# A change to a kernel

A Trainium2 kernel in raw Bass. Each change is traced through the code before it is run; then its result is given, and at the end why.

## The inputs

The reference program's inputs, by name, type and shape:

~~~text
x: float32 [8, 128, 256]
ctx_2048: float32 [8, 128, 256]
L0_attn_ln_w: float32 [256]
L0_attn_ln_b: float32 [256]
L0_attn_in_proj_w: float32 [1288, 256]
L0_attn_dt_bias: float32 [8]
L0_attn_A_log: float32 [8]
L0_attn_Dp: float32 [8]
L0_attn_norm_w: float32 [512]
L0_attn_out_proj_w: float32 [256, 512]
L0_attn_fc1_w: float32 [1024, 256]
L0_attn_fc1_b: float32 [1024]
L0_attn_fc2_w: float32 [256, 1024]
L0_attn_fc2_b: float32 [256]
L0_xattn_wq: float32 [256, 2048]
L0_xattn_wk: float32 [256, 512]
L0_xattn_wv: float32 [256, 512]
L0_xattn_wo: float32 [2048, 256]
L0_xattn_wk_ctx: float32 [256, 512]
L0_xattn_wv_ctx: float32 [256, 512]
L0_xattn_q_norm_w: float32 [128]
L0_xattn_k_norm_w: float32 [128]
L0_ffn_w_router: float32 [8, 256]
L0_ffn_wg: float32 [8, 640, 256]
L0_ffn_wu: float32 [8, 640, 256]
L0_ffn_wd: float32 [8, 256, 640]
L0_ffn_sg: float32 [2, 640, 256]
L0_ffn_su: float32 [2, 640, 256]
L0_ffn_sd: float32 [2, 256, 640]
~~~

## The kernel

This version passes the check below. Parts that the changes do not touch are left out, as marked.

~~~python
from contextlib import ExitStack
import numpy as np
import concourse.bass as bass
from concourse import mybir
ALU = mybir.AluOpType
ACT = mybir.ActivationFunctionType
AX_X = mybir.AxisListType.X
F32 = mybir.dt.float32
F32R = mybir.dt.float32r
U32 = mybir.dt.uint32
I32 = mybir.dt.int32
P = 128
BATCH, SEQ, DM = 8, 128, 256
TOK = BATCH * SEQ
KT = DM // P
HALF = 512
D_IN, HD, NH, NG = 512, 64, 8, 2
REP = NH // NG
PAIRS = NH // 2
INTER = 1024
IT1 = INTER // P
LN_EPS = 1e-5
AH, KVH, AD = 16, 4, 128
AREP = AH // KVH
MT = 2
NS = BATCH * KVH
N1, N2, N3 = NS - 3, NS - 2, NS - 1
LAST = BATCH - 1
QW = AREP * AD
MW = MT * P
RMS_EPS = 1e-6
E, NSH, FI = 8, 2, 640
NE = E + NSH
IT = FI // P
BLK = 256
NBLK = (2 * TOK + E * (BLK - 1)) // BLK
RAW_BX, RAW_DT, RAW = 1024, 1536, 1664
Z0, C0, BX0, DT0, WIN = 0, 512, 1024, 1280, 1408
Z_T, C_T = 4, 4
def products(pe, out, lhs, rhs, first, last):
    (lh, ll), (rh, rl) = lhs, rhs
# ... lines 42 to 47 stand in the diff
    turn = eng.alloc_register(name)
    eng.reg_mov(turn, first)
    return turn
def pool_wait(pool, sem, value, turn, step=1):
    if isinstance(value, int):
        pool.wait_ge(sem, value)
    else:
        pool.wait_ge(sem, turn)
        pool.reg_add(turn, turn, step)
def decoder_layer(nc, a, out):
    with ExitStack() as whole:
        dram = lambda name: a[name]
        def scope(ctx):
            sb = lambda name, shape, dt=F32, side=None: ctx.enter_context(nc.sbuf_tensor(name, shape, dt, side=side))
            ps = lambda name, shape: ctx.enter_context(nc.psum_tensor(name, shape, F32))
            given = []
            def sem(name):
                given.append(nc.alloc_semaphore(name=name))
                return given[-1]
            def give_back():
                if given:
                    nc.clear_and_free_semaphores(given)
                    nc.all_engine_barrier()
            ctx.callback(give_back)
            return sb, ps, sem
        sb, ps, sem = scope(whole)
        ident = sb("ident", [P, P])
        x_tok = sb("x_tok", [P, BATCH, DM])
        acc = sb("acc", [P, BATCH, DM])
        s_const = sem("s_const")
        wr = sb("wr", [P, KT, E])
        rank = sb("rank", [P, E])
        s_router = sem("s_router")
        s_zero = sem("s_zero")
        xs = nc.dram_tensor("rows_in", (NBLK * BLK, DM), F32, kind="Internal").ap()
        ys = nc.dram_tensor("rows_out", (NBLK * BLK, DM), F32, kind="Internal").ap()
        with ExitStack() as both:
            at = Attention(scope(both), nc, a, ident, x_tok, s_zero, xs)
            state_space_layer(nc, a, scope, ident, x_tok, acc, s_const, at, wr, rank, s_router)
        experts(nc, a, scope, ident, x_tok, acc, wr, rank, s_router, xs, ys, s_zero, out)
class Region:
    def __init__(self, tile):
        self.tile, self.used = tile, 0
    def take(self, *shape, dt=F32):
        n = int(np.prod(shape))
        t = self.tile[:, self.used:self.used + n]
        if dt != self.tile.dtype:
            t = t.bitcast(dt)
        self.used += n
        if len(shape) == 1:
            return t
        dims = ("a", "b", "c", "d")[:len(shape)]
        return t.rearrange(f"p ({' '.join(dims)}) -> p {' '.join(dims)}", **dict(zip(dims[1:], shape[1:])))
class Attention:
    def __init__(self, ctx, nc, a, eye, x_tok, s_zero, xs):
        self.sb, self.ps, self.sem = ctx
        self.nc, self.a, self.eye, self.x_tok, self.s_zero, self.xs = nc, a, eye, x_tok, s_zero, xs
        self.turn = {}
        self.under_h = self.sb("under_h", [P, 2 * KT * (TOK + WIN)], F32R)
        r = Region(self.under_h)
        self.h_hi, self.h_lo = r.take(KT, TOK, dt=F32R), r.take(KT, TOK, dt=F32R)
        self.win_hi, self.win_lo = r.take(KT, WIN, dt=F32R), r.take(KT, WIN, dt=F32R)
        r = Region(self.under_h)
        self.qT_hi, self.qT_lo = r.take(KVH, QW, dt=F32R), r.take(KVH, QW, dt=F32R)
        self.kT_hi, self.kT_lo = r.take(KVH, MW, dt=F32R), r.take(KVH, MW, dt=F32R)
        self.v_hi, self.v_lo = r.take(KVH, 2, AD, dt=F32R), r.take(KVH, 2, AD, dt=F32R)
        self.xT_hi, self.xT_lo = r.take(2, KT, P, dt=F32R), r.take(2, KT, P, dt=F32R)
        self.oT_hi = r.take(QW, dt=F32R)
        self.under_dt = self.sb("under_dt", [P, NH * P + PAIRS * DM + 2 * P + 2 * BATCH * NH + 2 * PAIRS])
        r = Region(self.under_dt)
        self.tri, self.wout, self.upper, self.lower = r.take(NH, P), r.take(PAIRS, DM), r.take(P), r.take(P)
        self.dt, self.dta = r.take(BATCH, NH), r.take(BATCH, NH)
        self.d_col, self.nw_col = r.take(2, PAIRS // 2), r.take(2, PAIRS // 2)
        r = Region(self.under_dt)
        self.prob, self.zero = r.take(2, AREP, MW), r.take(DM)
        self.small = [self.sb(n, [P, AREP]) for n in ("mx", "nb", "den", "rec")]
        self.mx, self.nb, self.den, self.rec = self.small
    def place(self):
        sb = lambda name, shape, dt=F32: self.sb(name, shape, dt, side="right")
        self.wq_hi = sb("wq_hi", [P, KT, KVH, AREP * AD], F32R)
# ... lines 128 to 137 left out
        self.ident = sb("ident_r", [P, P], F32R)
# ... lines 139 to 153 left out
    def place_over_pairs(self):
# ... lines 155 to 159 left out
        self.bx, self.b_ss = two[3][:, 0, :], two[3][:, 1, :]
        self.b_q, self.b_kv, self.b_p, self.b_s = two[0][:, 0, :], two[0][:, 1, :], two[1], two[2]
        self.b_o, self.b_w = two[3][:, 0, :], two[3][:, 1, :]
        self.a_const, self.a_xcur, self.a_ctx, self.a_xt, self.a_xhi, self.a_xlo = [
            self.sem(n) for n in ("a_const", "a_xcur", "a_ctx", "a_xt", "a_xhi", "a_xlo")]
        self.a_pj, self.a_qs, self.a_kvs, self.a_sqr, self.a_ss, self.a_sse = [
            self.sem(n) for n in ("a_pj", "a_qs", "a_kvs", "a_sqr", "a_ss", "a_sse")]
# ... lines 167 to 178 left out
    def x_bank(self, b):
        return self.b_kv if isinstance(b, int) and b == 0 else self.b_p[:, 0, :]
# ... lines 181 to 191 left out
    def project_banks(self, m):
        return (self.b_p[:, 0, :], self.b_p[:, 1, :]) if isinstance(m, int) and m == 1 else (self.b_q, self.b_kv)
    def pe_project(self, pe, b, g, m):
        b_q, b_kv = self.project_banks(m)
# ... lines 196 to 204 left out
        for k in range(KT):
            products(pe, b_q[:, :], (self.xT_hi[:, 0, k, :], self.xT_lo[:, 0, k, :]),
                     (self.wq_hi[:, k, g, :], self.wq_lo[:, k, g, :]), k == 0, k == KT - 1)
# ... lines 208 to 212 left out
    def pe_turn_qk(self, pe, m):
# ... lines 214 to 221 left out
        for h in range(AREP):
            pe.transpose(self.b_q[:, h * P:(h + 1) * P], self.q_r[:, h, :], self.eye[:, :])
# ... lines 224 to 226 left out
    def pe_scores(self, pe, g, n):
# ... lines 228 to 230 left out
        for h in range(AREP):
# ... lines 232 to 235 left out
            mm = pe.matmul(own, self.ident[:, :], self.mask[:, :], start=False, stop=True)
            if h % 2:
                mm.then_inc(self.a_s, 1)
    def pe_turn_p(self, pe, g, n, xt):
# ... lines 240 to 243 left out
        for t in range(MT):
            for h in range(AREP):
                mm = pe.transpose(self.b_p[:, t, h * P:(h + 1) * P], self.prob[:, g % 2, h, t * P:(t + 1) * P],
                                  self.eye[:, :])
        mm.then_inc(self.a_pt, 1)
    def pe_values(self, pe, g, n):
# ... lines 250 to 252 left out
        for t in range(MT):
            mm = products(pe, self.b_o[:, :], (self.v_hi[:, g, 1 - t, :], self.v_lo[:, g, 1 - t, :]),
# ... lines 255 to 290 left out
    def act_copies(self, act, g, m):
        c = g % 2
        b_q, b_kv = self.project_banks(m)
# ... lines 294 to 297 left out
        act.activation(self.q_s[:, c, :, :].rearrange("p h d -> p (h d)"), b_q[:, :], ACT.Copy).then_inc(self.a_qs, 1)
# ... lines 299 to 309 left out
    def act_qk(self, act, g, m):
        act.wait_ge(self.a_qt, m + 1)
        act.activation(self.qT_hi[:, g, :], self.b_q[:, :], ACT.Copy).then_inc(self.a_qhi, 1)
# ... lines 313 to 333 left out
    def act_p(self, act, n):
        act.wait_ge(self.a_pt, n + 1)
        act.wait_ge(self.a_pv, n)
        act.activation(self.pT_hi[:, :, :], self.b_p[:, :, :], ACT.Copy).then_inc(self.a_phi, 1)
    def act_o(self, act, n):
        act.wait_ge(self.a_pv, n + 1)
        act.wait_ge(self.a_wo, n)
        act.activation(self.oT_hi[:, :], self.b_o[:, :], ACT.Copy).then_inc(self.a_ohi, 1)
# ... lines 342 to 385 left out
    def dve_qk(self, dve, g, m):
        dve.wait_ge(self.a_qhi, m + 1)
        dve.tensor_tensor(self.qT_lo[:, g, :], self.b_q[:, :], self.qT_hi[:, g, :].bitcast(F32),
# ... lines 389 to 444 left out
    def dve_p(self, dve, n):
        dve.wait_ge(self.a_phi, n + 1)
        dve.tensor_tensor(self.pT_lo[:, :, :], self.b_p[:, :, :], self.pT_hi[:, :, :].bitcast(F32),
                          ALU.subtract).then_inc(self.a_plo, 1)
    def dve_o(self, dve, n):
        dve.wait_ge(self.a_ohi, n + 1)
        dve.tensor_tensor(self.oT_lo[:, :], self.b_o[:, :], self.oT_hi[:, :].bitcast(F32),
# ... lines 452 to 505 left out
        tail(eng)
    def pe_tail(self, pe):
        self.pe_turn_qk(pe, N2)
        self.pe_scores(pe, 1, N1)
        self.pe_out(pe, LAST - 1, 3, N1 - 2)
        self.pe_turn_p(pe, 0, N1 - 1, None)
        self.pe_scores(pe, 2, N2)
        self.pe_values(pe, 0, N1 - 1)
        self.pe_turn_qk(pe, N3)
        self.pe_turn_p(pe, 1, N1, None)
        self.pe_out(pe, LAST, 0, N1 - 1)
        self.pe_scores(pe, 3, N3)
        self.pe_values(pe, 1, N1)
        self.pe_turn_p(pe, 2, N2, None)
        self.pe_out(pe, LAST, 1, N1)
        self.pe_values(pe, 2, N2)
        self.pe_turn_p(pe, 3, N3, None)
        self.pe_out(pe, LAST, 2, N2)
        self.pe_values(pe, 3, N3)
        self.pe_out(pe, LAST, 3, N3)
    def act_tail(self, act):
        self.act_o(act, N1 - 2)
        self.act_qk(act, 2, N2)
        self.act_exp(act, 1, N1)
        self.act_p(act, N1 - 1)
        self.act_k(act, 3, N3)
        self.act_exp(act, 2, N2)
        self.act_o(act, N1 - 1)
        self.act_qk(act, 3, N3)
        self.act_p(act, N1)
        self.act_exp(act, 3, N3)
        self.act_o(act, N1)
        self.act_p(act, N2)
        self.act_o(act, N2)
        self.act_p(act, N3)
        self.act_o(act, N3)
    def dve_tails(self, dve):
        self.dve_rotate(dve, 3, N3)
        self.dve_o(dve, N1 - 2)
        self.dve_max(dve, 1, N1)
        self.dve_qk(dve, 2, N2)
        self.dve_v(dve, 3, N3)
        self.dve_squares(dve, 3, N3)
        self.dve_rec(dve, N1)
        self.dve_p(dve, N1 - 1)
        self.dve_max(dve, 2, N2)
        self.dve_tail(dve, LAST - 1)
        self.dve_rec(dve, N2)
        self.dve_o(dve, N1 - 1)
        self.dve_qk(dve, 3, N3)
        self.dve_p(dve, N1)
        self.dve_max(dve, 3, N3)
        self.dve_tail2(dve, LAST - 1)
        self.dve_o(dve, N1)
        self.dve_rec(dve, N3)
        self.dve_p(dve, N2)
        self.dve_o(dve, N2)
        self.dve_p(dve, N3)
        self.dve_o(dve, N3)
        self.dve_tail(dve, LAST)
        self.dve_tail2(dve, LAST)
    def pool_tail(self, pool):
        for g in range(1, KVH):
            self.pool_step(pool, LAST, g, False, True)
    def sp_program(self, sp):
        a, wo_raw = self.a, self.wo_raw
        def context(b):
            sp.wait_ge(self.a_xt, b)
            sp.dma_start(self.c_cur[:, None, :], a["ctx"][bass.ds(b, 1)].rearrange("b s d -> s b d")
                         ).then_inc(self.a_ctx, 16)
        def out_weights(g):
            sp.dma_start(wo_raw[:, :, :], a["wo"].rearrange("(h p) n -> p h n", p=P)
                         [:, g * AREP:(g + 1) * AREP, :]).then_inc(self.w_o, 16)
        out_weights(0)
        sp.wait_ge(self.a_const, 2)
        sp.dma_start(self.xs.rearrange("(p r) d -> p r d", p=P),
                     self.zero[:, None, :].broadcast_to([P, NBLK * BLK // P, DM])).then_inc(self.s_zero, 16)
        context(1)
        for g in range(1, KVH):
            sp.wait_ge(self.w_olo, g)
# ... lines 586 to 593 stand in the diff
        self.over_batches(dve, self.dve_step, self.dve_tails)
    def pool_program(self, pool):
        mv, ve, mh, r1 = self.mv, self.ve, self.mh, self.r1
        pool.memset(self.zero[:, :], 0.0).then_inc(self.a_const, 1)
        pool.wait_ge(self.a_const, 2)
        for name, first in (("ss", KVH + 3), ("rec", KVH + 1), ("xt", 2), ("mv", 1)):
            self.turn[name] = counter(pool, f"attn_{name}_turn", first)
        self.over_batches(pool, self.pool_step, self.pool_tail)
        pool.wait_ge(self.a_mv, BATCH)
        pool.tensor_scalar(ve[:, :], mv[:, 1:2], 1.0, LN_EPS, ALU.mult, ALU.add).then_inc(self.a_ve, 1)
        pool.wait_ge(self.a_ve, BATCH)
        pool.tensor_tensor(r1[:, :], ve[:, :], mh[:, 0:1], ALU.pow).then_inc(self.a_r1, 1)
def state_space_layer(nc, a, scope, ident, x_tok, acc, s_const, aw, wr, rank, s_router):
    with ExitStack() as layer:
        sb, ps, sem = scope(layer)
        h_hi, h_lo, win_hi, win_lo = aw.h_hi, aw.h_lo, aw.win_hi, aw.win_lo
        dt, dta, wout, d_col, nw_col = aw.dt, aw.dta, aw.wout, aw.d_col, aw.nw_col
        upper, lower, tri = aw.upper, aw.lower, aw.tri
        s_wout = sem("s_wout")
        s_norm_w = sem("s_norm_w")
        with ExitStack() as part:
            sb, ps, sem = scope(part)
            win_raw = sb("win_raw", [P, KT, RAW])
            fc1_raw = sb("fc1_raw", [P, KT, INTER])
            fc2_raw = sb("fc2_raw", [P, IT1, DM])
            fc1_hi = sb("fc1_hi", [P, KT, INTER], F32R)
            fc1_lo = sb("fc1_lo", [P, KT, INTER], F32R)
            fc2_hi = sb("fc2_hi", [P, IT1, DM], F32R)
            fc2_lo = sb("fc2_lo", [P, IT1, DM], F32R)
            g_f = sb("g_f", [P, 2, HALF])
            g_hi = sb("g_hi", [P, IT1, HALF], F32R)
            g_lo = sb("g_lo", [P, IT1, HALF], F32R)
            stats = sb("stats", [P, BATCH, 6])
            mv = sb("mv", [P, BATCH, 2])
            veps = sb("veps", [P, BATCH])
            rstd = sb("rstd", [P, BATCH])
            mhalf = sb("mhalf", [P, BATCH])
            xhat = sb("xhat", [P, BATCH, DM])
            h_f = sb("h_f", [P, KT, TOK])
            x2b = sb("x2b", [P, BATCH, DM])
            fc2_bias = sb("fc2_bias", [P, DM])
            lnw = sb("lnw", [P, KT])
            lnb = sb("lnb", [P, KT])
            fc1b = sb("fc1b", [P, IT1])
            dtb = sb("dtb", [NH, 1])
            alog = sb("alog", [P, BATCH, NH])
            dt_row = sb("dt_row", [NH, TOK])
            sp_x = sb("sp_x", [P, BATCH, NH])
            sp_abs = sb("sp_abs", [P, BATCH, NH])
            sp_e = sb("sp_e", [P, BATCH, NH])
            sp_u = sb("sp_u", [P, BATCH, NH])
            sp_ln = sb("sp_ln", [P, BATCH, NH])
            sp_d = sb("sp_d", [P, BATCH, NH])
            sp_r = sb("sp_r", [P, BATCH, NH])
            sp_t = sb("sp_t", [P, BATCH, NH])
            sp_s = sb("sp_s", [P, BATCH, NH])
            ea = sb("ea", [P, BATCH, NH])
            bank = [ps(f"bank{i}", [P, 512]) for i in range(8)]
            s_xq = [sem(f"s_xq{q}") for q in range(4)]
            s_small = sem("s_small")
            s_ident = sem("s_ident")
            s_ln = sem("s_ln")
            s_fc1 = [sem(f"s_fc1_{k}") for k in range(KT)]
            s_fc2 = sem("s_fc2")
            s_win = sem("s_win")
            s_fc2b = sem("s_fc2b")
            stats_ready = sem("stats_ready")
            mv_ready = sem("mv_ready")
            veps_ready = sem("veps_ready")
            mhalf_ready = sem("mhalf_ready")
            rstd_ready = sem("rstd_ready")
            xhat_ready = sem("xhat_ready")
            hT_ready = sem("hT_ready")
            hf_ready = sem("hf_ready")
            hhi_ready = sem("hhi_ready")
            hlo_ready = sem("hlo_ready")
            fc1hi_ready = sem("fc1hi_ready")
            fc1lo_ready = sem("fc1lo_ready")
            fc2hi_ready = sem("fc2hi_ready")
            fc2lo_ready = sem("fc2lo_ready")
# ... lines 674 to 705 left out
            with nc.Block() as block:
                @block.sync
                def _(sp_):
# ... lines 709 to 734 left out
                def _(act):
                    act.dma_start(ident[:, :], a["ident"]).then_inc(s_ident, 16)
# ... lines 737 to 789 left out
                def _(pool):
# ... lines 791 to 805 left out
                def _(dve):
# ... lines 807 to 912 left out
                def _(pe):
                    def turn_half(half):
                        for g in (2 * half, 2 * half + 1):
                            pe.wait_ge(xhat_ready, 2 * g + 2)
                            for k in range(KT):
                                for b in range(2):
                                    mm = pe.transpose(bank[(2 * g + k) % 4][:, b * P:(b + 1) * P],
                                                      xhat[:, 2 * g + b, k * P:(k + 1) * P], ident[:, :])
# ... lines 921 to 949 left out
                    def dt_turned():
                        pe.wait_ge(dtrow_ready, 2)
                        pe.wait_ge(gf_ready, 2 * IT1 - 1)
                        for b in range(BATCH):
                            pe.transpose(bank[2][:, b * NH:(b + 1) * NH], dt_row[:, b * P:(b + 1) * P],
                                         ident[0:NH, 0:NH]).then_inc(dtT_ready, 1)
# ... lines 956 to 986 left out
        with ExitStack() as part:
# ... lines 988 to 991 left out
            with ExitStack() as pairs:
                over, _, _ = scope(pairs)
# ... lines 994 to 1013 left out
            bz, bc, bb, bx, b_out, b_ss = aw.bz, aw.bc, aw.bb, aw.bx, aw.b_out, aw.b_ss
# ... lines 1015 to 1022 left out
            def chunk(c, j):
                pick = lambda t: t[:, :, bass.ds(j, 1), :].rearrange("p k g n -> p k (g n)")
                if c == 0:
                    return pick(wq_raw), pick(aw.wq_hi), pick(aw.wq_lo)
# ... lines 1027 to 1035 left out
            with nc.Block() as block:
                @block.sync
                def _(sp):
# ... lines 1039 to 1052 left out
                def _(pool):
# ... lines 1054 to 1110 left out
                def _(act):
# ... lines 1112 to 1116 left out
                    def copies(j):
# ... lines 1118 to 1121 left out
                        act.activation(bx_t[:, :, :], two(bx[:, :]), ACT.Copy).then_inc(m_x, 1)
# ... lines 1123 to 1162 left out
                def _(dve):
# ... lines 1164 to 1169 left out
                    def keep_x(n):
                        dve.wait_ge(m_xt, n + 1)
                        dve.wait_ge(m_y, n)
                        dve.tensor_copy(x_s[:, :], bx[:, 0:P]).then_inc(m_xs, 1)
# ... lines 1174 to 1244 left out
                                             ALU.mult).then_inc(w_tab, 1)
                    dve.scalar_tensor_tensor(aw.sk[:, :], sin[:, :], root, kwr[:, :], ALU.mult,
                                             ALU.mult).then_inc(w_tab, 1)
                    dve.tensor_scalar(aw.kw_col[:, :], aw.kw_raw[:, :], root, None, ALU.mult).then_inc(w_tab, 1)
                    dve.tensor_copy(aw.mask[:, :], mask_raw[:, P:MT * P]).then_inc(w_tab, 1)
                    dve.tensor_copy(aw.ident[:, :], ident[:, :]).then_inc(w_tab, 1)
                    over_pairs(dve, step)
                    dve.wait_ge(w_lo, BATCH)
                    aw.dve_rotate(dve, 0, 0)
                    aw.dve_squares(dve, 0, 0)
                    norm_stats(BATCH - 1)
                    aw.dve_v(dve, 0, 0)
                    norm(BATCH - 1)
                    aw.dve_rotate(dve, 1, 1)
                    aw.dve_squares(dve, 1, 1)
                    aw.dve_v(dve, 1, 1)
                    aw.dve_qk(dve, 0, 0)
                    aw.dve_program(dve)
                @block.tensor
                def _(pe):
                    def project(j, dst, col, tiles):
                        tok = bass.ds(j * TW, TW)
                        for i in range(tiles):
                            w = slice(col + i * P, col + (i + 1) * P)
                            for k in range(KT):
                                mm = products(pe, dst[:, i * TW:(i + 1) * TW], (win_hi[:, k, w], win_lo[:, k, w]),
                                              (h_hi[:, k, tok], h_lo[:, k, tok]), k == 0, k == KT - 1)
                        return mm
                    def project_z(j):
                        pe.wait_ge(m_dec, j * 2 + 1)
                        for q in range(2):
                            project(j, bz[:, q, :], Z0 + 2 * q * P, 2).then_inc(m_zp, 1)
                    def project_cbx(j):
                        pe.wait_ge(m_xs, j * 2)
                        project(j, bx[:, :], BX0, 2).then_inc(m_xp, 1)
                        pe.wait_ge(m_w, j * 2)
                        for q in range(2):
                            project(j, bc[:, q, :], C0 + 2 * q * P, 2).then_inc(m_cp, 1)
                    def sums(n, sz_):
                        pe.wait_ge(m_tri, n)
                        pe.wait_ge(m_dec, n)
                        pe.wait_ge(m_sz, sz_)
                        for q in range(2):
                            mm = pe.matmul(bz[:, q, :], lower[:, :],
                                           tri[:, 4 * q:4 * q + 4, :].rearrange("p h l -> p (h l)"),
                                           start=True, stop=True)
                        mm.then_inc(m_seg, 1)
                    def b_dot_c(j, c):
                        n = j * 2 + c
                        tk = slice(c * P, (c + 1) * P)
                        pe.wait_ge(m_x, j + 1)
                        pe.wait_ge(m_c, j * 2 + 2)
                        pe.wait_ge(m_w, n)
                        for r in range(REP):
                            for g in range(NG):
                                rows = slice(g * HD, (g + 1) * HD)
                                mm = pe.matmul(bc[:, g, r * P:(r + 1) * P], bx_t[rows, 0, tk], c_t[rows, r, tk],
                                               start=True, stop=True)
                        mm.then_inc(m_g, 1)
                        pe.wait_ge(m_xs, n)
                        pe.transpose(bx[:, 0:P], bx_t[:, 1, tk], ident[:, :]).then_inc(m_xt, 1)
                    def step(j, c, first, last):
                        n = j * 2 + c
                        if c and not last:
                            sums(n + 1, j * 2 + 2)
                        pe.wait_ge(m_w, n + 1)
                        pe.wait_ge(m_ti, n * 10 + 7)
                        pe.wait_ge(m_xs, n + 1)
                        pe.wait_ge(m_yd, n)
                        for g in range(NG):
                            rows = slice(g * HD, (g + 1) * HD)
                            mm = pe.matmul(bb[rows, :], x_s[:, rows],
                                           wts[:, g * REP:(g + 1) * REP, :].rearrange("p r l -> p (r l)"),
                                           start=True, stop=True)
                        mm.then_inc(m_y, 1)
                        if c == 0:
                            sums(n + 1, j * 2 + 2)
                            b_dot_c(j, 1)
                        elif not last:
                            project_cbx(j + 1)
# ... lines 1325 to 1330 stand in the diff
                            mm = pe.matmul(b_out[:, 0:DM], yg[:, i, :], wout[:, i, :], start=(i == 0),
                                           stop=(i == PAIRS - 1))
                        mm.then_inc(m_out, 1)
                        if c and not last:
                            b_dot_c(j + 1, 0)
                        if last and not c:
                            pe.wait_ge(m_x1, 1)
                            pe.wait_ge(w_small, 16 * 9)
                            pe.wait_ge(m_dec, BATCH)
                            aw.pe_x(pe, 0, None, x_tok[:, 0, :])
                        pe.wait_ge(m_sqs, n + 1)
                        pe.wait_ge(m_ve, n)
                        pe.matmul(b_ss[:, 0:2], sqs[:, :], ones[:, :], start=True, stop=True).then_inc(m_ss, 1)
                        if c and not last:
                            project_z(j + 1)
                    sums(0, 0)
                    project_cbx(0)
                    b_dot_c(0, 0)
                    project_z(0)
                    over_pairs(pe, step)
                    pe.wait_ge(m_w, BATCH)
# ... lines 1352 to 1358 stand in the diff
def before_on_bank(u):
    def banks(v):
        return (2 * (v % 2), 2 * (v % 2) + 1) if shared(v // IT) else (v % 4,)
    for v in range(u - 1, -1, -1):
        if set(banks(v)) & set(banks(u)):
            return v
    return -1
def shared(q):
    return q < 2 or q >= 2 + NBLK
def weights_of(q):
    return 0 if q < 2 else min(q - 1, NBLK + 1)
def outputs_before(q):
    return sum(4 if shared(g) else 2 for g in range(q))
def experts(nc, a, scope, ident, x_tok, accm, wr, rank, s_router, xs, ys, s_zero, out):
    NG_ = NBLK + 4
    LASTW = NBLK + 1
    ROOTS = ((0, 4), (4, 6), (6, 8))
    with ExitStack() as layer:
        sb, ps, sem = scope(layer)
        x_hi = sb("x_hi", [P, KT, TOK], F32R)
        x_lo = sb("x_lo", [P, KT, TOK], F32R)
        x_f = sb("x_f", [P, KT, TOK])
        gu_raw = [sb(f"gu_raw{i}", [P, 2, KT, FI]) for i in range(2)]
        dn_raw = [sb(f"dn_raw{i}", [P, IT, DM]) for i in range(2)]
        gu_hi = [sb(f"gu_hi{i}", [P, 2, KT, FI], F32R) for i in range(2)]
        gu_lo = [sb(f"gu_lo{i}", [P, 2, KT, FI], F32R) for i in range(2)]
        dn_hi = [sb(f"dn_hi{i}", [P, IT, DM], F32R) for i in range(2)]
        dn_lo = [sb(f"dn_lo{i}", [P, IT, DM], F32R) for i in range(2)]
        sg = sb("sg", [P, 3, HALF])
        hf = sb("hf", [P, 3, HALF])
        h_hi = sb("eh_hi", [P, 2, IT, HALF], F32R)
        h_lo = sb("eh_lo", [P, 2, IT, HALF], F32R)
        x_blk = [sb(f"x_blk{i}", [P, 2, DM]) for i in range(2)]
        xT_hi = [sb(f"xb_hi{i}", [P, KT, BLK], F32R) for i in range(2)]
        xT_lo = [sb(f"xb_lo{i}", [P, KT, BLK], F32R) for i in range(2)]
        y_sb = [sb(f"y_sb{i}", [P, DM]) for i in range(4)]
        upper = sb("upper_e", [P, P])
        counts = [sb(f"counts{i}", [P, 4 + BATCH, E]) for i in range(2)]
        ones = sb("ones_e", [P, P])
        logit = sb("logit", [P, BATCH, E])
        eneg = sb("eneg", [P, BATCH, E])
        e1 = sb("e1", [P, BATCH, E])
        sc = sb("sc", [P, BATCH, E])
        top = sb("top", [P, BATCH, 8])
        top_i = sb("top_i", [P, BATCH, 8], U32)
        top_f = sb("top_f", [P, 2, BATCH])
        sel2 = sb("sel2", [P, 2, BATCH, E])
        sel = sb("sel", [P, BATCH, E])
        each = sb("each", [P, 16])
        steps_ = sb("steps_", [P, 4])
        less = sb("less", [P, E, E])
        over = sb("over", [P, E, 4])
        blocks = sb("blocks", [P, E])
        earlier = sb("earlier", [P, E, E])
        first = sb("first", [P, E])
        past = sb("past", [P, E])
        base = sb("base", [P, E])
        pos = sb("pos", [P, BATCH, E])
        pos2 = sb("pos2", [P, 2, BATCH, E])
        slot_f = sb("slot_f", [P, 2, BATCH])
        slot = sb("slot", [P, 2, BATCH], U32)
        done_e = sb("done_e", [P, 16, E])
        own_f = sb("own_f", [P, 16])
        own = sb("own", [P, 16], I32)
        tot = sb("tot", [P, BATCH])
        inv = sb("inv", [P, BATCH])
        share = sb("share", [P, 2, BATCH])
        stats = sb("fstats", [P, BATCH, 6])
        mv = sb("fmv", [P, BATCH, 2])
        ve = sb("fve", [P, BATCH])
        rstd = sb("frstd", [P, BATCH])
        mh = sb("fmh", [P, BATCH])
        y = x_tok
        got = [gu_raw[k][:, :, :, :].rearrange("p s k n -> p (s k n)")[:, 0:BATCH * DM]
               .rearrange("p (b d) -> p b d", b=BATCH) for k in range(2)]
        bg = [ps(f"bg{i}", [P, 512]) for i in range(4)]
        bd = [ps(f"bd{i}", [P, 512]) for i in range(2)]
        bx = [ps(f"bx{i}", [P, 512]) for i in range(2)]
        e_gu = [sem(f"e_gu{i}") for i in range(2)]
        e_dn = [sem(f"e_dn{i}") for i in range(2)]
# ... lines 1439 to 1445 left out
        names = ("r_c2", "r_pad", "r_t", "r_f", "r_hi", "r_lo", "r_l", "r_c", "r_e", "r_v", "r_sel", "r_pf", "r_slot", "r_own",
                 "r_scat", "f_mh", "f_g", "f_sg", "f_h", "f_hhi", "f_hlo", "f_d", "f_acc", "f_xt", "f_xhi", "f_xlo",
                 "f_ye", "f_mix", "f_st", "f_mv", "f_ve", "f_r", "f_y", "f_out")
        (r_c2, r_pad, r_t, r_f, r_hi, r_lo, r_l, r_c, r_e, r_v, r_sel, r_pf, r_slot, r_own, r_scat, f_mh, f_g, f_sg, f_h,
# ... lines 1450 to 1457 left out
        def last_out(t):
            return (bd[0], bd[1], bx[0], bx[1])[t][:, 0:DM]
        flat_gu = lambda t: t[:, :, :, :].rearrange("p s k n -> p (s k n)")
        with nc.Block() as block:
            @block.sync
            def _(sp):
# ... lines 1464 to 1513 left out
            def _(pool):
# ... lines 1515 to 1538 left out
            def _(pe):
                def gate_up(q, i):
                    u, w = IT * q + i, weights_of(q)
                    c, ws = w % 2, slice(i * P, (i + 1) * P)
                    if i == 0:
                        if q < 2:
                            pe.wait_ge(r_lo, 2 * q + 2)
# ... lines 1546 to 1548 left out
                        pe.wait_ge(f_h, before_on_bank(u) + 1)
                    for dst, s in ((gate_of(u), 0), (up_of(u), 1)):
                        if i == 0:
                            pe.wait_ge(w_gl[c], 2 * (w // 2) + s + 1)
                        for k in range(KT):
                            if shared(q):
                                tok = slice((q % 2) * HALF, (q % 2 + 1) * HALF) if q < 2 else \
                                    slice((q - NBLK - 2) * HALF, (q - NBLK - 1) * HALF)
                                x2 = (x_hi[:, k, tok], x_lo[:, k, tok])
                            else:
                                x2 = (xT_hi[q % 2][:, k, :], xT_lo[q % 2][:, k, :])
                            mm = products(pe, dst, (gu_hi[c][:, s, k, ws], gu_lo[c][:, s, k, ws]), x2, k == 0, k == KT - 1)
                    mm.then_inc(f_g, 1)
                def down(q):
                    w = weights_of(q)
                    c = w % 2
                    pe.wait_ge(w_dl[c], w // 2 + 1)
                    if q == NG_ - 1:
                        for i in range(IT):
                            pe.wait_ge(f_hlo, IT * q + i + 1)
                            for t in range(4):
                                if i == 0 and t < 2:
                                    pe.wait_ge(f_acc, BATCH + 2 * t + 2)
                                elif i == 0:
                                    pe.wait_ge(f_xlo, NBLK)
                                ts = slice(t * P, (t + 1) * P)
                                mm = products(pe, last_out(t), (h_hi[:, q % 2, i, ts], h_lo[:, q % 2, i, ts]),
                                              (dn_hi[c][:, i, :], dn_lo[c][:, i, :]), i == 0, i == IT - 1)
                                if i == IT - 1:
                                    mm.then_inc(f_d, 1)
                        return
                    pe.wait_ge(f_hlo, IT * q + IT)
                    for t in range(4 if shared(q) else 2):
                        ts = slice(t * P, (t + 1) * P)
                        if shared(q):
                            o = bd[t // 2][:, (t % 2) * DM:(t % 2 + 1) * DM]
                            if t % 2 == 0:
                                if q == 0:
                                    pe.wait_ge(r_c, 1)
                                elif q == NBLK + 2:
                                    pe.wait_ge(f_ye, 2 * NBLK)
                                else:
                                    pe.wait_ge(f_acc, t + 2)
                        else:
                            o = bd[t][:, 0:DM]
                            if q == 2:
                                pe.wait_ge(f_acc, BATCH)
                            else:
                                pe.wait_ge(f_ye, 2 * (q - 3) + t + 1)
                        for i in range(IT):
                            mm = products(pe, o, (h_hi[:, q % 2, i, ts], h_lo[:, q % 2, i, ts]),
                                          (dn_hi[c][:, i, :], dn_lo[c][:, i, :]), i == 0, i == IT - 1)
                        mm.then_inc(f_d, 1)
                def turn_block(j):
                    pe.wait_ge(f_xb[j % 2], 16 * (j // 2 + 1))
                    if j >= 2:
                        pe.wait_ge(f_xlo, j - 1)
                    for k in range(KT):
                        for s in range(2):
                            mm = pe.transpose(bx[j % 2][:, k * BLK + s * P:k * BLK + (s + 1) * P],
                                              x_blk[j % 2][:, s, k * P:(k + 1) * P], ident[:, :])
                    mm.then_inc(f_xt, 1)
                def ranks():
                    pe.wait_ge(r_sel, 1)
                    pe.wait_ge(f_mh, 2)
                    pe.wait_ge(r_c2, 16)
                    flat = sel[:, :, :].rearrange("p b e -> p (b e)")
                    pe.matmul(bx[0][:, 0:BATCH * E], upper[:, :], flat, start=True, stop=True)
                    pe.matmul(bx[1][:, 0:BATCH * E], ones[:, :], flat, start=True, stop=True).then_inc(r_pf, 1)
                turned = (bd[0], bd[1], bx[0], bx[1])
                for q in range(4):
                    for k in range(KT):
                        for b in range(2):
                            mm = pe.transpose(turned[q][:, k * 256 + b * P:k * 256 + (b + 1) * P],
                                              x_tok[:, 2 * q + b, k * P:(k + 1) * P], ident[:, :])
                    mm.then_inc(r_t, 1)
                pe.wait_ge(s_router, 32)
                for b in range(BATCH):
                    pe.wait_ge(r_f, b // 2 + 1)
                    for k in range(KT):
# ... lines 1629 to 1634 stand in the diff
                    if q:
                        down(q - 1)
                    else:
                        ranks()
                    if 2 <= q <= NBLK:
# ... lines 1640 to 1645 stand in the diff
                down(NG_ - 1)
            @block.scalar
            def _(act):
                def gate(u):
                    if u >= 3:
                        act.wait_ge(f_h, u - 2)
                    act.wait_ge(f_g, u + 1)
                    act.activation(sg[:, u % 3, 0:width(u)], gate_of(u), ACT.Silu).then_inc(f_sg, 1)
                def round_h(u):
                    q, i = u // IT, u % IT
                    act.wait_ge(f_h, u + 1)
                    if q >= 2:
                        act.wait_ge(f_d, outputs_before(q - 1))
                    act.activation(h_hi[:, q % 2, i, 0:width(u)], hf[:, u % 3, 0:width(u)], ACT.Copy).then_inc(f_hhi, 1)
                def round_gu(w, s):
                    c = w % 2
                    if s == 0:
                        act.wait_ge(e_gu[c], 16 * (w // 2 + 1))
                        if w >= 2:
                            act.wait_ge(f_g, IT * (2 if w == 2 else w))
                    act.activation(gu_hi[c][:, s, :, :], gu_raw[c][:, s, :, :], ACT.Copy).then_inc(w_gh[c], 1)
                def round_dn(w):
                    c = w % 2
                    act.wait_ge(e_dn[c], 16 * (w // 2 + 1))
                    if w >= 2:
                        act.wait_ge(f_d, outputs_before(2 if w == 2 else w))
                    act.activation(dn_hi[c][:, :, :], dn_raw[c][:, :, :], ACT.Copy).then_inc(w_dh[c], 1)
                def round_x(j):
                    act.wait_ge(f_xt, j + 1)
                    if j >= 2:
                        act.wait_ge(f_g, IT * (j + 1))
                    act.activation(xT_hi[j % 2][:, :, :].rearrange("p k t -> p (k t)"), bx[j % 2][:, :],
                                   ACT.Copy).then_inc(f_xhi, 1)
                    if j + 2 < NBLK:
                        if j == 0:
                            act.wait_ge(r_scat, 16 * 2 * BATCH)
                        act.dma_start(x_blk[j % 2][:, :, :],
                                      xs[(j + 2) * BLK:(j + 3) * BLK, :].rearrange("(s p) d -> p s d", p=P)
                                      ).then_inc(f_xb[j % 2], 16)
                def evict(j, s):
                    n = 2 * j + s
                    act.wait_ge(f_d, outputs_before(2 + j) + s + 1)
                    if n >= 4:
                        act.wait_ge(f_ys[n % 4], 16 * (n // 4))
                    act.activation(y_sb[n % 4][:, :], bd[s][:, 0:DM], ACT.Copy).then_inc(f_ye, 1)
                act.dma_start(upper[:, :], a["upper"]).then_inc(r_c2, 16)
                turned = (bd[0], bd[1], bx[0], bx[1])
                for q in range(4):
                    act.wait_ge(r_t, q + 1)
                    act.activation(x_f[:, :, q * 256:(q + 1) * 256], turned[q][:, :].rearrange("p (k t) -> p k t", k=KT),
                                   ACT.Copy).then_inc(r_f, 1)
                round_gu(0, 0)
                round_gu(0, 1)
                act.wait_ge(r_c, 1)
                act.activation(eneg[:, :, :], logit[:, :, :], ACT.Exp, scale=-1.0).then_inc(r_e, 1)
                for q in range(NG_):
                    w = weights_of(q) + 1
                    if q:
                        round_h(IT * q - 1)
                    gate(IT * q)
                    gate(IT * q + 1)
                    round_h(IT * q)
                    if q and w <= LASTW:
                        round_gu(w, 0)
                    round_h(IT * q + 1)
                    if q == 0:
                        round_dn(0)
                    elif w <= LASTW:
                        round_gu(w, 1)
                        round_dn(w)
                    gate(IT * q + 2)
                    if 2 <= q <= NBLK:
                        round_x(q - 1)
                    if 3 <= q <= NBLK + 2:
                        evict(q - 3, 0)
                        evict(q - 3, 1)
                    gate(IT * q + 3)
                    round_h(IT * q + 2)
                    gate(IT * q + 4)
                    round_h(IT * q + 3)
# ... lines 1726 to 1729 left out
            def _(dve):
# ... lines 1731 to 1751 left out
                def rest_x(j):
                    dve.wait_ge(f_xhi, j + 1)
                    dve.tensor_tensor(xT_lo[j % 2][:, :, :].rearrange("p k t -> p (k t)"), bx[j % 2][:, :],
                                      xT_hi[j % 2][:, :, :].rearrange("p k t -> p (k t)").bitcast(F32),
                                      ALU.subtract).then_inc(f_xlo, 1)
                def add(q):
                    for t in range(4):
                        b = (q % 2) * 4 + t
                        dve.wait_ge(f_d, outputs_before(q) + t // 2 * 2 + 2)
                        dve.tensor_tensor(accm[:, b, :], bd[t // 2][:, (t % 2) * DM:(t % 2 + 1) * DM], x_tok[:, b, :],
                                          ALU.add).then_inc(f_acc, 1)
                def add_last(b):
# ... lines 1764 to 1768 left out
                    else:
                        dve.wait_ge(f_d, outputs_before(q) + t // 2 * 2 + 2)
                        o = bd[t // 2][:, (t % 2) * DM:(t % 2 + 1) * DM]
# ... lines 1772 to 1806 left out
                def places():
# ... lines 1808 to 1810 left out
                    step(dve.tensor_copy(counts[0][:, 4:, :], per_b(bx[1])))
# ... lines 1812 to 1822 left out
                    did(dve.tensor_tensor(pos[:, :, :], per_b(bx[0]), base[:, None, :].broadcast_to([P, BATCH, E]),
# ... lines 1824 to 1860 left out
                for q in range(4):
                    s = slice(q * 256, (q + 1) * 256)
                    dve.wait_ge(r_f, q + 1)
                    dve.tensor_copy(x_hi[:, :, s], x_f[:, :, s]).then_inc(r_hi, 1)
                    dve.wait_ge(r_hi, q + 1)
                    dve.tensor_tensor(x_lo[:, :, s], x_f[:, :, s], x_hi[:, :, s].bitcast(F32),
                                      ALU.subtract).then_inc(r_lo, 1)
# ... lines 1868 to 1870 left out
                dve.tensor_scalar(logit[:, :, :], bd[0][:, 0:BATCH * E].rearrange("p (b e) -> p b e", e=E), -87.0,
# ... lines 1872 to 1927 left out
def _host_arrays(inputs):
# ... lines 1929 to 1945 left out
    return {
        "x": f("x"), "ctx": f("ctx_2048"),
        "ident": np.eye(P, dtype=np.float32),
# ... lines 1949 to 1978 left out
~~~

## The check

Each version is built for the chip and then run in the instruction-level simulator with its race detector on. The run must end, and the outputs must be finite and agree with the reference within bounds. A version can fail by a data race, a semaphore race, a deadlock, NaN or inf, wrong values, a read of memory that it has not written, or a refusal by the build. The simulator fills memory that was never written with NaN and refuses most reads of bytes that still belong to an earlier tile. The race detector takes semaphore waits and drains, with what follows from them, as order. Queue order serves between TensorE's matmuls and transposes, except in the row-tile case below; on another engine it does not order a compute instruction's write after an earlier compute instruction's read, whatever the distance. It also counts as data races, when nothing orders them, two engines on one PSUM bank and 32-partition quadrant, reads included; two matmuls from different row tiles of one tiling mode into one bank and quadrant; and two Pool instructions in which different Q7 cores both read or both write the same 16 partitions, the cores being counted from each operand's start partition. A wait on an engine's compute instruction covers its earlier compute instructions. Most reads of SBUF or PSUM bytes last written under another tensor's name are refused, padding included.

## Change 1, to the kernel above

~~~diff
--- before.py
+++ after.py
@@ -42,6 +42,9 @@
     pe.matmul(out, lh, rh, start=first, stop=False)
     pe.matmul(out, lh, rl, start=False, stop=False)
     return pe.matmul(out, ll, rh, start=False, stop=last)
+def spare(pe, out, lhs, rhs, n):
+    for _ in range(n):
+        pe.matmul(out, lhs, rhs, start=True, stop=True)
 def met(eng, sem):
     eng.wait_ge(sem, 1)
 def counter(eng, name, first):
@@ -586,8 +589,11 @@
             out_weights(g)
         with sp.Fori(2, BATCH) as b:
             context(b)
+    def pe_spare(self, pe, out, n):
+        spare(pe, out, self.ident[:, :], self.wq_hi[:, 0, 0, 0:DM], n)
     def pe_program(self, pe):
         self.over_batches(pe, self.pe_step, self.pe_tail)
+        self.pe_spare(pe, self.b_q[:, 0:DM], 28)
     def act_program(self, act):
         self.over_batches(act, self.act_step, self.act_tail)
     def dve_program(self, dve):
@@ -1325,6 +1331,7 @@
                         else:
                             pe.wait_ge(w_lo, BATCH - 1)
                             aw.pe_project(pe, 0, 0, 0)
+                            aw.pe_spare(pe, aw.b_o[:, 0:DM], 10)
                         pe.wait_ge(m_yg, n + 1)
                         pe.wait_ge(m_pre, n)
                         for i in range(PAIRS):
@@ -1352,7 +1359,9 @@
                     aw.pe_project(pe, 0, 1, 1)
                     pe.wait_ge(w_lo, BATCH)
                     aw.pe_project(pe, 0, 2, 2)
+                    aw.pe_spare(pe, aw.b_o[:, 0:DM], 10)
                     aw.pe_turn_qk(pe, 0)
+                    aw.pe_spare(pe, aw.b_o[:, 0:DM], 18)
                     pe.wait_ge(m_pre, BATCH)
                     pe.wait_ge(m_ve, BATCH)
                     aw.pe_program(pe)
@@ -1629,6 +1638,8 @@
                         mm = pe.matmul(bd[0][:, b * E:(b + 1) * E], x_f[:, k, b * P:(b + 1) * P], wr[:, k, :],
                                        start=(k == 0), stop=(k == KT - 1))
                 mm.then_inc(r_l, 1)
+                pe.wait_ge(r_lo, 1)
+                spare(pe, bx[1][:, 0:256], x_hi[:, 0, 0:P], x_hi[:, 0, 0:256], 16)
                 for q in range(NG_):
                     gate_up(q, 0)
                     gate_up(q, 1)
@@ -1640,6 +1651,8 @@
                         turn_block(q - 1)
                     gate_up(q, 2)
                     gate_up(q, 3)
+                    if q == 0:
+                        spare(pe, bd[1][:, 0:256], x_hi[:, 0, 0:P], x_hi[:, 0, 0:256], 28)
                     gate_up(q, 4)
                     if q == 1:
                         turn_block(0)
~~~

### Trace

1. The diff, in its order.
   - Hunk 1 adds the module function `spare`, which issues n matmuls with `start=True, stop=True` and no increment.
   - Hunk 2 adds `pe_spare` (stationary `self.ident`, moving `self.wq_hi[:, 0, 0, 0:DM]`) and 28 matmuls into `b_q[:, 0:256]` after the attention loop and tail.
   - Hunk 3 adds 10 into `aw.b_o[:, 0:256]` in the pair step, after `aw.pe_project(pe, 0, 0, 0)`.
   - Hunk 4 adds 10 before and 18 after `aw.pe_turn_qk(pe, 0)`, into `b_o`.
   - Hunk 5 adds `pe.wait_ge(r_lo, 1)` and 16 into `bx[1][:, 0:256]`, reading `x_hi`.
   - Hunk 6 adds 28 into `bd[1][:, 0:256]` at q=0.

2. Operand legality. `ident_r` is [128,128] F32R, and `wq_hi` is [128,2,4,512] F32R, so the moving slice is [128,256]. Output is 128 partitions by 256 fp32, 1 KiB, inside one 2 KiB bank. In the experts part, `x_hi[:, 0, 0:P]` is [128,128] and `x_hi[:, 0, 0:256]` is [128,256], both F32R. Contraction is over all 128 rows, so no new row tile of 32 or 64 rows appears. TensorE reads SBUF and writes PSUM. Nothing is refused here.

3. Hunk 3, which bank. `self.bx, self.b_ss = two[3][:, 0, :], two[3][:, 1, :]` and `self.b_o, self.b_w = two[3][:, 0, :], ...`. So `b_o` is the pair phase's `bx` bank, still in use during the pairs. Does a reader of `bx` remain when the spares write? The call sits beside waits for `BATCH - 1`, opposite the `last and not c` work, so it belongs to j=3, c=1, n=7. The last PE write to the bank is the transpose of `b_dot_c(3, 1)`, issued in step n=6. Its reader is `keep_x(7)`: `dve.tensor_copy(x_s[:, :], bx[:, 0:P]).then_inc(m_xs, 1)`. Step n=7 has already executed `pe.wait_ge(m_xs, n + 1)`, which is 8. ACT's `bx_t` copy for j=3 was met by `m_x >= 4` in `b_dot_c`.

4. A hidden DVE or ACT read of `bx` could still exist. A comparison tests this: in an earlier c=1 step, `project_cbx(j + 1)` rewrites all of `bx` at nearly the same place, behind `m_xs >= 2j + 2` and the same step waits. With j=3 that value is 8, the value already waited. Any reader protected on trips j=0 to 2 has the same protection at n=7.

5. Who wrote `aw.ident` before this first, earlier use? The write is `dve.tensor_copy(aw.ident[:, :], ident[:, :]).then_inc(w_tab, 1)`, which stands before `over_pairs(dve, step)`. PE does not visibly wait on `w_tab` here. However, `m_xs` reaching 8 comes from the eighth `keep_x`, a DVE instruction inside `over_pairs` and so later than the ident copy. A wait on an engine's compute instruction covers its earlier compute instructions, so the read is ordered. `ident_r` is written under its own name.

6. `wq_hi[:, 0, 0, 0:256]`: `aw.pe_project(pe, 0, 0, 0)` stands one line above and reads `wq_hi[:, k, 0, :]` for k=0 and 1, a superset, after `w_lo >= 7`. The same wait serves the spares. The later weight chunks go to other groups or tensors as `pick` of `bass.ds(j, 1)` shows for c=0.

7. Accumulation state. The Trainium skill's PSUM page says `first_mm` clears the written bits of the whole bank over the quadrants written. Is a group open in `two[3][:, 0, :]`? Its last content was a finished transpose. `pe_project` has closed its group in `b_q`, a different bank. `b_out` and `b_ss` are separate names; `b_ss` is `two[3][:, 1, :]`, the other bank. No open group loses its bits.

8. Hunk 4. After `over_pairs`, project (1,1) uses `b_p` and (2,2) uses `b_q` and `b_kv`. `b_o` first carries a value in `pe_values(…, 0)`, inside `pe_program`, and ACT's `act_o(0)` reads it only after `a_pv >= 1`, which PE raises later than the spares. Neither the 10 nor the 18 meets a reader. The `q_r` data and the `b_q` transposes are untouched.

9. Hunk 2. Last use of `b_q`: `pe_turn_qk(pe, N3)`, read by `act_qk(3, 31)` and `dve_qk(3, 31)`. In `act_tail` the first precedes `act_o(N3)`; in `dve_tails` the second precedes `dve_o(N3)`. `dve_o(N3)` produces `oT_lo`, an operand of the final `pe_out(LAST, 3, N3)`; its wait is left out, but the kernel before the change needs that order for its own data. The spares follow it on PE. `dve_tail(LAST)` handles the output sums, placed in `b_w`; its body is left out, but the name `b_w` is bank `two[3][:, 1, :]`, not `b_q`.

10. The 28 carry no increment. Could later phases overwrite `wq_hi` while they read it? Each scope's exit runs `nc.all_engine_barrier()` after the Block, before the experts work starts. In the experts part the recycled banks are written first by PE, and ACT reads only after `r_t`, raised by a later PE instruction. MATMULs complete in program order according to the skill's TensorE page, so that increment covers the spares too.

11. Hunk 5. `r_lo` is raised by DVE after `x_hi[:, :, 0:256]` and its remainder, for q=0. Can this wait hang? DVE needs `r_f >= 1`, ACT needs `r_t >= 1`, and PE has issued all four `r_t` increments before. PE even waited `r_f >= 4` at b=6. The slices read are columns 0 to 255, exactly the first trip's write. Only DVE raises `r_lo`, so no competing increment exists.

12. `bx[1]` is `turned[3]`; ACT's read ends with `r_f = 4`, waited before. Its next use is `ranks()`, a PE write with `start=True`, and DVE's `counts` copy follows that result. The router logits sit in `bd[0]`, a different bank from the spares.

13. Hunk 6, q=0: `ranks()` has filled `bx[0]` and `bx[1]`, which DVE may be reading now. The spares go to `bd[1]`, which is neither. `bd[1]` was `turned[1]`, freed by `r_f >= 2`. `bd[0]`, which held the logits, is again another bank. The first valued write to `bd[1]` is `down(0)`, t=2, at q=1, after the 28; `add(0)` waits for `f_d`. `gate_of` and `up_of` for q=0 use the `bg` banks per `before_on_bank`. No conflict.

14. Weighing: no added write meets a live reader or an open group, and the new wait is already satisfiable. The riskiest access is the `b_o` write at n=7 on the live `bx` bank with the early read of `ident_r`; `pe.wait_ge(m_xs, n + 1)` closes both. What remains is left-out lines only. The forecast is that the version passes.

Verdict before the run: it passes the check (chance of passing: 92 in 100).

### Result

The version passed the check. It also gave the right result on a Trainium2 chip.

## Why change 1 passed

A near version failed with a data race:

~~~text
PsumBankConflict: PSUM bank conflict (core 0): Activation READ(two1) and the earlier PE WRITE(two1) both use PSUM bank 2, partitions 0-31, and nothing orders them: the earlier instruction is PE instruction #777 and engine Activation is only synchronized with PE instructions through #758.
Prior Instruction I-3508 :  PE Matmult out=[dt.float32@two1_set:[[1024, 128], [1, 256]]] in=[dt.float32r@wq_hi_set:[[4096, 128], [1, 256]], dt.float32r@ident_r_set:[[128, 128], [1, 128]]] start_tensor_calc=True stop_tensor_calc=True tile_size=(128, 128) tile_position=(0, 0) 
[cut]
~~~

From that version to this one:

~~~diff
--- before.py
+++ after.py
@@ -1332,5 +1332,5 @@
                             pe.wait_ge(w_lo, BATCH - 1)
                             aw.pe_project(pe, 0, 0, 0)
-                            aw.pe_spare(pe, aw.b_p[:, 0, 0:DM], 10)
+                            aw.pe_spare(pe, aw.b_o[:, 0:DM], 10)
                         pe.wait_ge(m_yg, n + 1)
                         pe.wait_ge(m_pre, n)
@@ -1360,7 +1360,7 @@
                     pe.wait_ge(w_lo, BATCH)
                     aw.pe_project(pe, 0, 2, 2)
-                    aw.pe_spare(pe, aw.b_p[:, 0, 0:DM], 10)
+                    aw.pe_spare(pe, aw.b_o[:, 0:DM], 10)
                     aw.pe_turn_qk(pe, 0)
-                    aw.pe_spare(pe, aw.b_p[:, 0, 0:DM], 18)
+                    aw.pe_spare(pe, aw.b_o[:, 0:DM], 18)
                     pe.wait_ge(m_pre, BATCH)
                     pe.wait_ge(m_ve, BATCH)
~~~

The easiest place to break is the choice of output bank for the discarded matmuls at the end of the pairs and the start of attention. Their bank must have no pending reader on another engine.

In the pair step at n=7, `b_o` is `two[3][:, 0, :]`, the bank of `bx`. Its last printed reader is `keep_x(7)`, and `pe.wait_ge(m_xs, n + 1)` has already required 8. After the pairs, no printed access gives `b_o` a value before `pe_values`. ACT reads it in `act_o` only after `act.wait_ge(self.a_pv, n + 1)`, behind a later PE instruction.

The near version wrote `aw.b_p[:, 0, 0:DM]` instead. That is `two[1]`, and `project_banks(1)` puts the second projection there for ACT. The message shows a spare matmul (`wq_hi`, `ident_r`, 256 columns) as PE #777, while Activation was synchronized only through #758, on bank 2. Likely the reader is the ACT copy of that projection, and the spare one of those after `aw.pe_project(pe, 0, 2, 2)`. The cut message does not name the site.

The rule of one engine per bank and quadrant unless ordered comes from the message, and the Trainium skill's PSUM page states the same hazard.

The trace in hindsight. Steps 3, 4 and 8 decided it: they show `bx` released by `m_xs` at 8 and `b_o` idle until `pe_values`. Step 8 placed the second projection in `b_p` but did not draw out that this bank still had a reader.

Step 10 is false in "Each scope's exit runs `nc.all_engine_barrier()`": `give_back` runs it only `if given`, and `over, _, _ = scope(pairs)` takes no semaphore function. The scope of `Attention` does allocate semaphores, so its exit has the barrier.

Step 5 rested on the unseen place of the `keep_x` calls, step 9 on the left-out waits of `pe_out` and on `dve_tail` using `b_w`, and step 13 on the left-out `gate_of` and `up_of`. The pass settles these for the simulator; the chip's right result is separate evidence.

To carry over. When discarded matmuls are added to keep TensorE busy, check for their output bank, under every alias, that each earlier reader on another engine is covered by a wait PE has already met, and that each later reader waits for a PE instruction after them.
